# A change to a kernel

A Trainium2 kernel in raw Bass. Each change is traced through the code before it is run; then its result is given, and at the end why.

## The inputs

From the reference program:

~~~python
kernel_name = 'mk_recurrent_d1_jaxref_r8_cbadb0'
_drawn_inputs = setup_inputs
def setup_inputs(seed: int=0):
    np.random.seed(seed)
    _w = jnp.asarray
    def _L0_attn_setup():
        import jax, jax.numpy as jnp
        import numpy as np
        import math
        D_MODEL = 128
        D_QUERY = 64
        key = jax.random.key(seed)
        k1, k2, k3, k4 = jax.random.split(key, 4)
        X = jax.random.normal(k1, (4, 512, D_MODEL), dtype=jnp.float32)
        Wq = jax.random.normal(k2, (D_MODEL, D_QUERY), dtype=jnp.float32) * (1.0 / math.sqrt(D_MODEL))
        Wk = jax.random.normal(k3, (D_MODEL, D_QUERY), dtype=jnp.float32) * (1.0 / math.sqrt(D_MODEL))
        Wv = jax.random.normal(k4, (D_MODEL, D_MODEL), dtype=jnp.float32) * (1.0 / math.sqrt(D_MODEL))
        return {'X': X, 'Wq': Wq, 'Wk': Wk, 'Wv': Wv}
    _L0_attn_in = _L0_attn_setup()
    def _L0_ffn_setup():
        import jax, jax.numpy as jnp
        import numpy as np
        D = 128
        H = 512
        E = 8
        B, N = (2, 256)
        key = jax.random.key(seed)
        ks = jax.random.split(key, 5)
        x = jax.random.normal(ks[0], (B, N, D), dtype=jnp.float32)
        W1 = jax.random.normal(ks[1], (E, D, H), dtype=jnp.float32) / np.sqrt(D)
        W2 = jax.random.normal(ks[2], (E, H, D), dtype=jnp.float32) / np.sqrt(H)
        Wg = jax.random.normal(ks[3], (D, E), dtype=jnp.float32) / np.sqrt(D)
        bg = jax.random.normal(ks[4], (E,), dtype=jnp.float32) * 0.01
        return {'x': x, 'W1': W1, 'W2': W2, 'Wg': Wg, 'bg': bg}
    _L0_ffn_in = _L0_ffn_setup()
    _d = {'L0_attn_X': _L0_attn_in['X'], 'L0_attn_Wq': _L0_attn_in['Wq'], 'L0_attn_Wk': _L0_attn_in['Wk'], 'L0_attn_Wv': _L0_attn_in['Wv'], 'L0_ffn_W1': _L0_ffn_in['W1'], 'L0_ffn_W2': _L0_ffn_in['W2'], 'L0_ffn_Wg': _L0_ffn_in['Wg'], 'L0_ffn_bg': _L0_ffn_in['bg']}
    _x0 = _d['L0_attn_X']
    _d['L0_attn_X'] = jax.random.normal(jax.random.fold_in(jax.random.key(seed), 1), (32, 256, 128), dtype=_x0.dtype)
    del _x0
    return _d
def setup_inputs(seed=0):
    import zlib
    import numpy as np
    out = dict(_drawn_inputs(seed))
    spreads = {}
    factors = {'L0_ffn_bg': 6.415}
    for name, (base, spread) in spreads.items():
        noise = np.random.default_rng([zlib.crc32(name.encode()), seed]).standard_normal(out[name].shape)
        drawn = base * np.exp(spread * noise) if base else spread * noise
        out[name] = jnp.asarray(drawn.astype(out[name].dtype))
    for name, factor in factors.items():
        out[name] = (out[name] * factor).astype(out[name].dtype)
    return out
~~~

## The kernel

This version passes the check below.

~~~python
from contextlib import ExitStack
import concourse.bass as bass
from concourse import mybir
P = 128
ALU = mybir.AluOpType
ACT = mybir.ActivationFunctionType
F32 = mybir.dt.float32
F16 = mybir.dt.float16
I32 = mybir.dt.int32
AX = mybir.AxisListType
EPS = 1e-5
BIG = 3.0e38
XN_SCALE = 1024.0
W_TOP = 16384.0
def pipeline(eng, count, unroll, warm, stages):
    last = count + max(lag for lag, _ in stages)
    lo = -(-warm // unroll) * unroll
    turns = max(0, (count - lo) // unroll)
    hi = lo + turns * unroll
    def peeled(s):
        for lag, step in stages:
            k = s - lag
            if 0 <= k < count:
                step(k, k // unroll, k % unroll, k)
    for s in range(min(lo, last) if turns else last):
        peeled(s)
    if turns:
        with eng.Fori(0, turns) as t:
            for j in range(unroll):
                for lag, step in stages:
                    k = lo + j - lag
                    step(t * unroll + k, t + k // unroll, k % unroll, k)
        for s in range(hi, last):
            peeled(s)
def routed_block(nc, X, Wq, Wk, Wv, W1, W2, Wg, bg, out):
    B, T, D = X.shape
    DQ = Wq.shape[1]
    E, _, H = W1.shape
    TOKENS = B * T
    NT = TOKENS // P
    TB = T // P
    GROUP = 4
    NG = NT // GROUP
    HC = H // P
    SLOTS = NT + E - 1
    NPAD = SLOTS - NT
    ROW = 3 * D + 1
    VW = D + E
    assert D == P and TB == 2 and H == 4 * P
    x_tiles = X.rearrange("b (h p) d -> p (b h) d", p=P)
    out_rows = out.rearrange("b t d -> (b t) d")
    w1_dram = W1.rearrange("e d h -> d e h")
    w2_dram = W2.rearrange("e (c p) d -> p (e c) d", p=P)
    bg_row = bg.rearrange("(o e) -> o e", o=1)
    buf = nc.dram_tensor("sorted_rows", (SLOTS * P, ROW), F32, kind="Internal").ap()
    ctx = ExitStack()
    with ctx:
        def sb(name, shape, dt=F32):
            return ctx.enter_context(nc.sbuf_tensor(name, shape, dt))
        def sem(name):
            return ctx.enter_context(nc.semaphore(name))
        x_all = sb("x_all", [P, NT * D])
        xn_all = sb("xn_all", [P, NT * D])
        xnT_all = sb("xnT_all", [P, NT * P])
        v_all = sb("v_all", [P, NT * VW])
        w1_all = sb("w1_all", [P, E * H])
        w1_hi = sb("w1_hi", [P, E * H], F16)
        w1_lo = sb("w1_lo", [P, E * H], F16)
        w2_all = sb("w2_all", [P, E * H])
        wvg = sb("wvg", [P, VW])
        wq_sb = sb("wq_sb", [P, DQ])
        wk_sb = sb("wk_sb", [P, DQ])
        wqT = sb("wqT", [DQ, P])
        wkT = sb("wkT", [DQ, P])
        a_sb = sb("a_sb", [P, P])
        bg_sb = sb("bg_sb", [P, E])
        ident = sb("ident", [P, P])
        mask = sb("mask", [P, 2 * P])
        stats = sb("stats", [P, 2, GROUP, 6])
        moments = sb("moments", [P, 4, GROUP, 2])
        var_eps = sb("var_eps", [P, 4, GROUP])
        rstd = sb("rstd", [P, 4, GROUP])
        neg_half = sb("neg_half", [P, GROUP])
        xn_ring = sb("xn_ring", [P, 2, GROUP * D])
        xnT_ring = sb("xnT_ring", [P, 2, GROUP * P])
        logits = xn_ring[:, 0, 0:NT * E]
        RC = 4
        C_WORDS = RC * (ROW + D) + 2 * H
        taken = [0]
        def in_x_all(*shape):
            size = 1
            for n in shape:
                size *= n
            view = x_all[:, taken[0]:taken[0] + size]
            taken[0] += size
            if len(shape) == 2:
                return view.rearrange("p (a b) -> p a b", a=shape[0])
            return view
        first_key = sb("first_key", [P, E])
        best = sb("best", [P, NT])
        is_best = in_x_all(NT, E)
        chosen = in_x_all(E, NT)
        running = in_x_all(E, NT)
        zeros = in_x_all(E * NT)
        row_tot = sb("row_tot", [P, E])
        before = sb("before", [P, E])
        below = sb("below", [P, P])
        ones = sb("ones", [P, P])
        total = sb("total", [P, E])
        total_i = sb("total_i", [P, E], I32)
        tiles_i = sb("tiles_i", [P, E], I32)
        tiles = sb("tiles", [P, E])
        tiles_end = sb("tiles_end", [P, E])
        base = sb("base", [P, E])
        cum_total = sb("cum_total", [P, E])
        pads_before = sb("pads_before", [P, E])
        offset = sb("offset", [P, E])
        pos_f = sb("pos_f", [P, NT])
        ids = sb("ids", [P, NT, 2], I32)
        tile_no = sb("tile_no", [P, SLOTS])
        tile_ge = in_x_all(SLOTS, E)
        expert_f = sb("expert_f", [P, SLOTS])
        expert_i = sb("expert_i", [P, SLOTS], I32)
        pad_no = sb("pad_no", [P, NPAD])
        pad_ge = sb("pad_ge", [P, NPAD, E])
        pad_f = sb("pad_f", [P, NPAD])
        pad_i = sb("pad_i", [P, NPAD], I32)
        pad_row = sb("pad_row", [P, ROW])
        w_absmax = sb("w_absmax", [P, 1])
        w_top = sb("w_top", [P, 1])
        w_pow = sb("w_pow", [P, 1])
        w_recip = sb("w_recip", [P, 1])
        w_scale = sb("w_scale", [P, 1])
        h_scale = sb("h_scale", [P, 1])
        taken[0] = C_WORDS
        RB = 4
        y_sb = in_x_all(2, T)
        masked = in_x_all(2, 3 * P)
        neg_max = sb("neg_max", [P, 2, TB])
        probs = sb("probs", [P, 2, 3 * P])
        prob_sum = sb("prob_sum", [P, 4, TB])
        inv_sum = sb("inv_sum", [P, 2, TB])
        probsT = sb("probsT", [P, 2, 3 * P])
        rows = in_x_all(RB * TB, ROW + 1)
        taken[0] = 0
        tile_in = in_x_all(RC, ROW)
        xs_hi = sb("xs_hi", [P, 2, P], F16)
        xs_lo = sb("xs_lo", [P, 2, P], F16)
        hidden = in_x_all(2, H)
        tanh_y = sb("tanh_y", [P, 2, D])
        y_gate = sb("y_gate", [P, 2, D])
        y_att = sb("y_att", [P, 2, D])
        tile_out = in_x_all(RC, D)
        bank = [ctx.enter_context(nc.psum_tensor(f"bank{i}", [P, 512], F32)) for i in range(8)]
        w_loaded = sem("w_loaded")
        w1_loaded = sem("w1_loaded")
        w2_loaded = sem("w2_loaded")
        x_loaded = [sem(f"x_loaded{i}") for i in range(4)]
        const_step = sem("const_step")
        consts_ready = sem("consts_ready")
        wT_done = sem("wT_done")
        wT_copied = sem("wT_copied")
        a_done = sem("a_done")
        a_ready = sem("a_ready")
        stats_done = sem("stats_done")
        moments_ready = sem("moments_ready")
        eps_added = sem("eps_added")
        rstd_ready = sem("rstd_ready")
        xn_ready = sem("xn_ready")
        xn_stored = sem("xn_stored")
        xnT_done = sem("xnT_done")
        xnT_ready = sem("xnT_ready")
        xnT_stored = sem("xnT_stored")
        v_done = sem("v_done")
        v_ready = sem("v_ready")
        route_step = sem("route_step")
        counts_in = sem("counts_in")
        counts_done = sem("counts_done")
        places_ready = sem("places_ready")
        experts_ready = sem("experts_ready")
        pads_ready = sem("pads_ready")
        scale_ready = sem("scale_ready")
        w_split = sem("w_split")
        hi_ready = sem("hi_ready")
        y_done = sem("y_done")
        y_ready = sem("y_ready")
        scores_done = sem("scores_done")
        masked_ready = sem("masked_ready")
        probs_ready = sem("probs_ready")
        probsT_done = sem("probsT_done")
        probsT_ready = sem("probsT_ready")
        att_done = sem("att_done")
        inv_ready = sem("inv_ready")
        row_x = [sem(f"row_x{i}") for i in range(RB)]
        row_xn = sem("row_xn")
        row_ids = sem("row_ids")
        row_att = sem("row_att")
        row_sent = [sem(f"row_sent{i}") for i in range(RB)]
        pads_sent = sem("pads_sent")
        in_loaded = [sem(f"in_loaded{i}") for i in range(RC)]
        xsT_done = sem("xsT_done")
        xs_hi_ready = sem("xs_hi_ready")
        xs_lo_ready = sem("xs_lo_ready")
        up_done = sem("up_done")
        hidden_ready = sem("hidden_ready")
        down_done = sem("down_done")
        tanh_ready = sem("tanh_ready")
        gate_ready = sem("gate_ready")
        gated_ready = sem("gated_ready")
        out_ready = sem("out_ready")
        out_sent = [sem(f"out_sent{i}") for i in range(RC)]
        def steady(eng, *waits):
            counts = [n if isinstance(n, int) else eng.to_reg(n) for _, n in waits]
            eng.wait_ge(consts_ready, 3)
            for (s, _), n in zip(waits, counts):
                eng.wait_ge(s, n)
        block = ctx.enter_context(nc.Block())
        @block.sync
        def _(sp):
            def load_x(g, turn, slot, least):
                if least >= 4:
                    sp.wait_ge(x_loaded[slot], 16 * turn)
                sp.dma_start(x_all[:, bass.ds(g * (GROUP * D), GROUP * D)],
                             x_tiles[:, bass.ds(g * GROUP, GROUP), :]).then_inc(x_loaded[slot], 16)
            def load_row_x(i, turn, slot, least):
                if least >= RB:
                    sp.wait_ge(row_sent[slot], 16 * TB * turn)
                sp.dma_start(rows[:, slot * TB:(slot + 1) * TB, 0:D],
                             x_tiles[:, bass.ds(i * TB, TB), :]).then_inc(row_x[slot], 16)
            def load_tile(k, turn, slot, least):
                if least >= RC:
                    sp.wait_ge(out_sent[slot], 16 * turn)
                sp.dma_start(tile_in[:, slot, :], buf[bass.ds(k * P, P), :]).then_inc(in_loaded[slot], 16)
            for g in range(2):
                load_x(g, 0, g, 0)
            sp.dma_start(wvg[:, 0:D], Wv).then_inc(w_loaded, 16)
            sp.dma_start(wvg[:, D:VW], Wg).then_inc(w_loaded, 16)
            sp.dma_start(wq_sb[:, :], Wq).then_inc(w_loaded, 16)
            sp.dma_start(wk_sb[:, :], Wk).then_inc(w_loaded, 16)
            sp.dma_start(bg_sb[:, :], bg_row.partition_broadcast(P)).then_inc(w_loaded, 16)
            for g in range(2, 4):
                load_x(g, 0, g, 0)
            with sp.Fori(1, NG // 4) as t:
                for j in range(4):
                    load_x(t * 4 + j, t, j, 4)
            sp.dma_start(w1_all[:, :].rearrange("p (e h) -> p e h", e=E), w1_dram).then_inc(w1_loaded, 16)
            sp.dma_start(w2_all[:, :].rearrange("p (c d) -> p c d", d=D), w2_dram).then_inc(w2_loaded, 16)
            sp.wait_ge(xn_ready, NG)
            pipeline(sp, B, RB, RB, [(0, load_row_x)])
            sp.wait_ge(pads_sent, 16 * NPAD)
            for slot in range(RB):
                sp.wait_ge(row_sent[slot], 16 * TB * (B // RB))
            pipeline(sp, SLOTS, RC, RC, [(0, load_tile)])
            for slot in range(RC):
                sp.wait_ge(out_sent[slot], 16 * len(range(slot, SLOTS, RC)))
        @block.gpsimd
        def _(pool):
            pool.memset(neg_half[:, :], -0.5)
            pool.memset(ones[:, :], 1.0)
            pool.memset(ident[:, :], 0.0).then_inc(const_step, 1)
            pool.memset(mask[:, :], 0.0).then_inc(const_step, 1)
            pool.memset(below[:, :], 1.0).then_inc(const_step, 1)
            pool.wait_ge(const_step, 3)
            pool.affine_select(out=ident[:, :], in_=ident[:, :], compare_op=ALU.not_equal, fill=1.0,
                               base=0, pattern=[[-1, P]], channel_multiplier=1).then_inc(consts_ready, 1)
            pool.affine_select(out=mask[:, P:2 * P], in_=mask[:, P:2 * P], compare_op=ALU.is_ge, fill=-BIG,
                               base=0, pattern=[[-1, P]], channel_multiplier=1).then_inc(consts_ready, 1)
            pool.affine_select(out=below[:, :], in_=below[:, :], compare_op=ALU.is_gt, fill=0.0,
                               base=0, pattern=[[1, P]], channel_multiplier=-1).then_inc(consts_ready, 1)
            def rstd_of(g, turn, slot, least):
                steady(pool, (moments_ready, g + 1))
                pool.tensor_scalar(var_eps[:, slot, :], moments[:, slot, :, 1], EPS, None,
                                   ALU.add).then_inc(eps_added, 1)
                pool.wait_ge(eps_added, g + 1)
                pool.tensor_tensor(rstd[:, slot, :], var_eps[:, slot, :], neg_half[:, :],
                                   ALU.pow).then_inc(rstd_ready, 1)
            def store(g, turn, slot, least):
                pool.wait_ge(xn_ready, g + 1)
                pool.tensor_copy(xn_all[:, bass.ds(g * (GROUP * D), GROUP * D)],
                                 xn_ring[:, slot % 2, :]).then_inc(xn_stored, 1)
                pool.wait_ge(xnT_ready, g + 1)
                pool.tensor_copy(xnT_all[:, bass.ds(g * (GROUP * P), GROUP * P)],
                                 xnT_ring[:, slot % 2, :]).then_inc(xnT_stored, 1)
            pool.wait_ge(consts_ready, 3)
            pipeline(pool, NG, 4, 4, [(0, rstd_of), (2, store)])
            pool.iota(ids[:, :, 0], pattern=[[P, NT]], base=0, channel_multiplier=1).then_inc(consts_ready, 1)
            pool.memset(zeros[:, :], 0.0)
            pool.memset(pad_row[:, 0:3 * D], 0.0)
            pool.memset(pad_row[:, 3 * D:ROW].bitcast(I32), TOKENS)
            for e in range(E):
                pool.memset(first_key[:, e:e + 1], float(E - e))
            pool.iota(pad_no[:, :], pattern=[[P, NPAD]], base=0, channel_multiplier=1,
                      allow_small_or_imprecise_dtypes=True)
            pool.iota(tile_no[:, :], pattern=[[1, SLOTS]], base=0, channel_multiplier=0,
                      allow_small_or_imprecise_dtypes=True).then_inc(consts_ready, 1)
            pool.wait_ge(pads_ready, 1)
            for m in range(NPAD):
                pool.indirect_dma_start(out=buf[:, :], in_=pad_row[:, :], in_offset=None,
                                        out_offset=bass.IndirectOffsetOnAxis(ap=pad_i[:, m:m + 1], axis=0),
                                        bounds_check=SLOTS * P - 1,
                                        oob_is_err=False).then_inc(pads_sent, 16)
            def send(i, turn, slot, least):
                steady(pool, (row_x[slot], 16 * (turn + 1)), (row_xn, i + 1), (row_ids, i + 1),
                       (row_att, i + 1))
                for h in range(TB):
                    r = rows[:, slot * TB + h, :]
                    pool.indirect_dma_start(
                        out=buf[:, :], in_=r[:, 0:ROW], in_offset=None,
                        out_offset=bass.IndirectOffsetOnAxis(ap=r[:, ROW:ROW + 1].bitcast(I32), axis=0),
                        bounds_check=SLOTS * P - 1, oob_is_err=False).then_inc(row_sent[slot], 16)
            pipeline(pool, B, RB, RB, [(0, send)])
            def send_out(k, turn, slot, least):
                steady(pool, (out_ready, k + 1))
                pool.indirect_dma_start(
                    out=out_rows, in_=tile_out[:, slot, :], in_offset=None,
                    out_offset=bass.IndirectOffsetOnAxis(
                        ap=tile_in[:, slot, 3 * D:ROW].bitcast(I32), axis=0),
                    bounds_check=TOKENS - 1, oob_is_err=False).then_inc(out_sent[slot], 16)
            pipeline(pool, SLOTS, RC, RC, [(0, send_out)])
        @block.scalar
        def _(act):
            act.wait_ge(wT_done, 2)
            act.copy(wqT[:, :], bank[7][0:DQ, 0:P]).then_inc(wT_copied, 1)
            act.copy(wkT[:, :], bank[7][0:DQ, P:2 * P]).then_inc(wT_copied, 1)
            act.wait_ge(a_done, 1)
            act.copy(a_sb[:, :], bank[7][:, 2 * P:3 * P]).then_inc(a_ready, 1)
            def xnT_out(g, turn, slot, least):
                act.wait_ge(xnT_done, g + 1)
                if least >= 2:
                    act.wait_ge(v_done, g - 1)
                    act.wait_ge(xnT_stored, g - 1)
                act.copy(xnT_ring[:, slot % 2, :], bank[slot % 2][:, :]).then_inc(xnT_ready, 1)
            def v_out(g, turn, slot, least):
                act.wait_ge(v_done, g + 1)
                for h in range(2):
                    last = act.copy(v_all[:, bass.ds(g * (GROUP * VW) + h * 2 * VW, 2 * VW)],
                                    bank[2 + 2 * (slot % 2) + h][:, 0:2 * VW])
                last.then_inc(v_ready, 1)
            pipeline(act, NG, 4, 4, [(0, xnT_out), (1, v_out)])
            act.wait_ge(scale_ready, 1)
            def y_out(i, turn, slot, least):
                act.wait_ge(y_done, i + 1)
                if least >= 2:
                    act.wait_ge(scores_done, i - 1)
                act.copy(y_sb[:, slot % 2, :],
                         bank[6 + slot % 2][:, 0:T]).then_inc(y_ready, 1)
            def softmax(i, turn, slot, least):
                s = slot % 2
                act.wait_ge(masked_ready, i + 1)
                if least >= 2:
                    act.wait_ge(probsT_done, i - 1)
                if least >= 4:
                    act.wait_ge(inv_ready, i - 3)
                act.activation(probs[:, s, 0:P], masked[:, s, 0:P], ACT.Exp, bias=neg_max[:, s, 0:1],
                               scale=-1.0, accum_out=prob_sum[:, slot, 0:1])
                act.activation(probs[:, s, P:3 * P], masked[:, s, P:3 * P], ACT.Exp, bias=neg_max[:, s, 1:2],
                               scale=-1.0, accum_out=prob_sum[:, slot, 1:2]).then_inc(probs_ready, 1)
            def rest(i, turn, slot, least):
                if least >= RB:
                    act.wait_ge(row_sent[slot], 16 * TB * turn)
                act.copy(rows[:, slot * TB:(slot + 1) * TB, D:2 * D],
                         xn_all[:, bass.ds(i * (TB * D), TB * D)].rearrange("p (n d) -> p n d", d=D)
                         ).then_inc(row_xn, 1)
                act.activation(w1_hi[:, bass.ds(i * P, P)], w1_all[:, bass.ds(i * P, P)], ACT.Copy,
                               scale=w_scale[:, 0:1]).then_inc(hi_ready, 1)
            pipeline(act, B, 4, 8, [(0, y_out), (1, softmax), (2, rest)])
            def gelu(k, turn, slot, least):
                s = slot % 2
                act.wait_ge(up_done, k + 1)
                if least >= 2:
                    act.wait_ge(down_done, k - 1)
                act.activation(hidden[:, s, :], bank[s][:, :], ACT.Gelu_apprx_tanh,
                               scale=h_scale[:, 0:1]).then_inc(hidden_ready, 1)
            def tanh(k, turn, slot, least):
                s = slot % 2
                act.wait_ge(down_done, k + 1)
                if least >= 2:
                    act.wait_ge(gate_ready, k - 1)
                act.activation(tanh_y[:, s, :], bank[2 + s][:, 0:D], ACT.Tanh,
                               scale=0.5).then_inc(tanh_ready, 1)
            pipeline(act, SLOTS, 4, 4, [(0, gelu), (1, tanh)])
        @block.vector
        def _(dve):
            def stats_of(g, turn, slot, least):
                dve.wait_ge(x_loaded[slot], 16 * (turn + 1))
                if least >= 2:
                    dve.wait_ge(moments_ready, g - 1)
                for j in range(GROUP):
                    last = dve.bn_stats(stats[:, slot % 2, j, :],
                                        x_all[:, bass.ds(g * (GROUP * D) + j * D, D)])
                last.then_inc(stats_done, 1)
                if least >= 4:
                    dve.wait_ge(xn_ready, g - 3)
                    dve.wait_ge(eps_added, g - 3)
                steady(dve, (stats_done, g + 1))
                for j in range(GROUP):
                    last = dve.bn_aggr(moments[:, slot, j, :], stats[:, slot % 2, j, :])
                last.then_inc(moments_ready, 1)
            def normalise(g, turn, slot, least):
                dve.wait_ge(rstd_ready, g + 1)
                dve.wait_ge(moments_ready, g + 1)
                if least >= 2:
                    dve.wait_ge(xnT_done, g - 1)
                    dve.wait_ge(xn_stored, g - 1)
                for j in range(GROUP):
                    last = dve.tensor_scalar(xn_ring[:, slot % 2, j * D:(j + 1) * D],
                                             x_all[:, bass.ds(g * (GROUP * D) + j * D, D)],
                                             moments[:, slot, j, 0:1], rstd[:, slot, j:j + 1],
                                             ALU.subtract, ALU.mult)
                last.then_inc(xn_ready, 1)
            dve.wait_ge(consts_ready, 3)
            pipeline(dve, NG, 4, 4, [(0, stats_of), (1, normalise)])
            steps = [0]
            def then(ins):
                steps[0] += 1
                ins.then_inc(route_step, 1)
                dve.wait_ge(route_step, steps[0])
            lg = logits.rearrange("p (n e) -> p n e", e=E)
            chosen_flat = chosen[:, :, :].rearrange("p e n -> p (e n)")
            running_flat = running[:, :, :].rearrange("p e n -> p (e n)")
            by_tile = chosen[:, :, :].rearrange("p e n -> p n e")
            run_by_tile = running[:, :, :].rearrange("p e n -> p n e")
            dve.wait_ge(v_ready, NG)
            dve.wait_ge(xn_stored, NG)
            dve.wait_ge(consts_ready, 5)
            dve.wait_ge(w_loaded, 80)
            then(dve.tensor_tensor(lg, v_all[:, :].rearrange("p (n v) -> p n v", v=VW)[:, :, D:VW],
                                   bg_sb[:, None, :].broadcast_to([P, NT, E]), ALU.add))
            then(dve.tensor_reduce(best[:, :], lg, AX.X, ALU.max))
            then(dve.tensor_tensor(is_best[:, :, :], lg, best[:, :, None].broadcast_to([P, NT, E]), ALU.is_ge))
            then(dve.tensor_tensor(is_best[:, :, :], is_best[:, :, :],
                                   first_key[:, None, :].broadcast_to([P, NT, E]), ALU.mult))
            then(dve.tensor_reduce(best[:, :], is_best[:, :, :], AX.X, ALU.max))
            then(dve.tensor_tensor(by_tile, first_key[:, None, :].broadcast_to([P, NT, E]),
                                   best[:, :, None].broadcast_to([P, NT, E]), ALU.is_equal))
            then(dve.tensor_tensor_scan(running_flat, zeros[:, :], chosen_flat, 0.0, ALU.add, ALU.add))
            dve.memset(before[:, 0:1], 0.0)
            then(dve.tensor_copy(before[:, 1:E], running[:, 0:E - 1, NT - 1]))
            then(dve.tensor_tensor(row_tot[:, :], running[:, :, NT - 1], before[:, :], ALU.subtract))
            dve.engine_nop().then_inc(counts_in, 1)
            dve.wait_ge(counts_done, 1)
            lower = bank[5][:, 0:E]
            then(dve.tensor_copy(total[:, :], bank[5][:, E:2 * E]))
            then(dve.tensor_scalar(total_i[:, :], total[:, :], float(P - 1), None, ALU.add))
            then(dve.tensor_scalar(tiles_i[:, :], total_i[:, :], 7, None, ALU.arith_shift_right))
            then(dve.tensor_copy(tiles[:, :], tiles_i[:, :]))
            then(dve.tensor_tensor_scan(tiles_end[:, :], zeros[:, 0:E], tiles[:, :], 0.0, ALU.add, ALU.add))
            then(dve.tensor_tensor(base[:, :], tiles_end[:, :], tiles[:, :], ALU.subtract))
            then(dve.tensor_scalar(base[:, :], base[:, :], float(P), None, ALU.mult))
            then(dve.tensor_tensor(offset[:, :], base[:, :], before[:, :], ALU.subtract))
            then(dve.scalar_tensor_tensor(offset[:, :], offset[:, :], -1.0, lower, ALU.add, ALU.add))
            then(dve.tensor_tensor(run_by_tile, run_by_tile, offset[:, None, :].broadcast_to([P, NT, E]), ALU.add))
            then(dve.tensor_tensor(running_flat, running_flat, chosen_flat, ALU.mult))
            then(dve.tensor_reduce(pos_f[:, :], run_by_tile, AX.X, ALU.add))
            dve.tensor_copy(ids[:, :, 1], pos_f[:, :]).then_inc(places_ready, 1)
            then(dve.tensor_tensor_scan(cum_total[:, :], zeros[:, 0:E], total[:, :], 0.0, ALU.add, ALU.add))
            then(dve.tensor_tensor(cum_total[:, :], cum_total[:, :], total[:, :], ALU.subtract))
            then(dve.tensor_tensor(pads_before[:, :], base[:, :], cum_total[:, :], ALU.subtract))
            then(dve.tensor_tensor(pad_ge[:, :, :], pad_no[:, :, None].broadcast_to([P, NPAD, E]),
                                   pads_before[:, None, :].broadcast_to([P, NPAD, E]), ALU.is_ge))
            then(dve.tensor_tensor(pad_ge[:, :, :], pad_ge[:, :, :],
                                   total[:, None, :].broadcast_to([P, NPAD, E]), ALU.mult))
            then(dve.tensor_reduce(pad_f[:, :], pad_ge[:, :, :], AX.X, ALU.add))
            dve.tensor_tensor(pad_i[:, :], pad_f[:, :], pad_no[:, :], ALU.add).then_inc(pads_ready, 1)
            then(dve.tensor_tensor(tile_ge[:, :, :], tile_no[:, :, None].broadcast_to([P, SLOTS, E]),
                                   tiles_end[:, None, :].broadcast_to([P, SLOTS, E]), ALU.is_ge))
            then(dve.tensor_reduce(expert_f[:, :], tile_ge[:, :, :], AX.X, ALU.add))
            dve.tensor_scalar(expert_i[:, :], expert_f[:, :], float(E - 1), None,
                              ALU.min).then_inc(experts_ready, 1)
            dve.wait_ge(w1_loaded, 16)
            then(dve.tensor_reduce(w_absmax[:, :], w1_all[:, :], AX.X, ALU.max, apply_absolute_value=True))
            dve.engine_nop().then_inc(counts_in, 1)
            dve.wait_ge(counts_done, 2)
            then(dve.tensor_reduce(w_top[:, :], bank[5][:, 0:P], AX.X, ALU.max))
            then(dve.tensor_scalar(w_top[:, :], w_top[:, :], 1e-30, None, ALU.max))
            then(dve.tensor_scalar(w_pow[:, :].bitcast(I32), w_top[:, :].bitcast(I32), 0x7F800000, None,
                                   ALU.bitwise_and))
            then(dve.reciprocal(w_recip[:, :], w_pow[:, :]))
            then(dve.tensor_scalar(h_scale[:, :], w_pow[:, :], 1.0 / (W_TOP * XN_SCALE), None, ALU.mult))
            dve.tensor_scalar(w_scale[:, :], w_recip[:, :], W_TOP, None, ALU.mult).then_inc(scale_ready, 1)
            dve.wait_ge(scale_ready, 1)
            dve.wait_ge(places_ready, 1)
            def mask_max(i, turn, slot, least):
                s = slot % 2
                if least >= 2:
                    dve.wait_ge(probs_ready, i - 1)
                steady(dve, (scores_done, i + 1))
                dve.tensor_tensor_reduce(masked[:, s, 0:P], bank[s][:, 0:P], mask[:, P:2 * P],
                                         -(DQ ** -0.5), BIG, ALU.add, ALU.min, neg_max[:, s, 0:1])
                dve.tensor_tensor_reduce(masked[:, s, P:3 * P], bank[s][:, P:3 * P], mask[:, :],
                                         -(DQ ** -0.5), BIG, ALU.add, ALU.min,
                                         neg_max[:, s, 1:2]).then_inc(masked_ready, 1)
            def probsT_out(i, turn, slot, least):
                s = slot % 2
                dve.wait_ge(probsT_done, i + 1)
                if least >= 2:
                    dve.wait_ge(att_done, i - 1)
                dve.tensor_copy(probsT[:, s, :], bank[2 + s][:, 0:3 * P]).then_inc(probsT_ready, 1)
            def att_out(i, turn, slot, least):
                s = slot % 2
                dve.wait_ge(probs_ready, i + 1)
                if least >= 2:
                    dve.wait_ge(row_att, i - 1)
                dve.reciprocal(inv_sum[:, s, :], prob_sum[:, slot, :]).then_inc(inv_ready, 1)
                dve.wait_ge(hi_ready, i + 1)
                dve.scalar_tensor_tensor(w1_lo[:, bass.ds(i * P, P)], w1_all[:, bass.ds(i * P, P)],
                                         w_scale[:, 0:1], w1_hi[:, bass.ds(i * P, P)], ALU.mult,
                                         ALU.subtract).then_inc(w_split, 1)
                if least >= RB:
                    dve.wait_ge(row_sent[slot], 16 * TB * turn)
                r = rows[:, slot * TB:(slot + 1) * TB, :]
                dve.tensor_copy(r[:, :, 3 * D:3 * D + 2].bitcast(I32),
                                ids[:, bass.ds(i * TB, TB), :]).then_inc(row_ids, 1)
                dve.wait_ge(att_done, i + 1)
                dve.wait_ge(inv_ready, i + 1)
                dve.tensor_tensor(r[:, :, 2 * D:3 * D],
                                  bank[4 + s][:, 0:T].rearrange("p (n d) -> p n d", d=D),
                                  inv_sum[:, s, :, None].broadcast_to([P, TB, D]),
                                  ALU.mult).then_inc(row_att, 1)
            pipeline(dve, B, 4, 8, [(0, mask_max), (1, probsT_out), (2, att_out)])
            def split_xs(k, turn, slot, least):
                s = slot % 2
                dve.wait_ge(xsT_done, k + 1)
                if least >= 2:
                    dve.wait_ge(up_done, k - 1)
                xsT = bank[4 + s][:, 0:P]
                dve.tensor_scalar(xs_hi[:, s, :], xsT, XN_SCALE, None, ALU.mult).then_inc(xs_hi_ready, 1)
                dve.wait_ge(xs_hi_ready, k + 1)
                dve.scalar_tensor_tensor(xs_lo[:, s, :], xsT, XN_SCALE, xs_hi[:, s, :], ALU.mult,
                                         ALU.subtract).then_inc(xs_lo_ready, 1)
            def combine(k, turn, slot, least):
                s = slot % 2
                dve.wait_ge(tanh_ready, k + 1)
                if least >= 2:
                    dve.wait_ge(gated_ready, k - 1)
                dve.scalar_tensor_tensor(y_gate[:, s, :], tanh_y[:, s, :], 1.0,
                                         bank[2 + s][:, 0:D], ALU.add,
                                         ALU.mult).then_inc(gate_ready, 1)
                dve.wait_ge(gate_ready, k + 1)
                if least >= 2:
                    dve.wait_ge(out_ready, k - 1)
                dve.tensor_tensor(y_att[:, s, :], y_gate[:, s, :], tile_in[:, slot, 2 * D:3 * D],
                                  ALU.mult).then_inc(gated_ready, 1)
                dve.wait_ge(gated_ready, k + 1)
                if least >= RC:
                    dve.wait_ge(out_sent[slot], 16 * turn)
                dve.scalar_tensor_tensor(tile_out[:, slot, :], y_att[:, s, :], 0.5, tile_in[:, slot, 0:D],
                                         ALU.mult, ALU.add).then_inc(out_ready, 1)
            pipeline(dve, SLOTS, 4, 8, [(0, split_xs), (3, combine)])
        @block.tensor
        def _(pe):
            pe.wait_ge(consts_ready, 3)
            pe.wait_ge(w_loaded, 80)
            pe.transpose(bank[7][0:DQ, 0:P], wq_sb[:, :], ident[:, :]).then_inc(wT_done, 1)
            pe.transpose(bank[7][0:DQ, P:2 * P], wk_sb[:, :], ident[:, :]).then_inc(wT_done, 1)
            pe.wait_ge(wT_copied, 2)
            pe.matmul(bank[7][:, 2 * P:3 * P], wqT[:, :], wkT[:, :], start=True, stop=True).then_inc(a_done, 1)
            def xnT_of(g, turn, slot, least):
                pe.wait_ge(xn_ready, g + 1)
                if least >= 2:
                    pe.wait_ge(xnT_ready, g - 1)
                for j in range(GROUP):
                    last = pe.transpose(bank[slot % 2][:, j * P:(j + 1) * P],
                                        xn_ring[:, slot % 2, j * D:(j + 1) * D], ident[:, :])
                last.then_inc(xnT_done, 1)
            def v_of(g, turn, slot, least):
                pe.wait_ge(xnT_ready, g + 1)
                if least >= 2:
                    pe.wait_ge(v_ready, g - 1)
                for j in range(GROUP):
                    b = bank[2 + 2 * (slot % 2) + j // 2]
                    last = pe.matmul(b[:, (j % 2) * VW:(j % 2 + 1) * VW],
                                     xnT_ring[:, slot % 2, j * P:(j + 1) * P], wvg[:, :],
                                     start=True, stop=True)
                last.then_inc(v_done, 1)
            pipeline(pe, NG, 4, 4, [(0, xnT_of), (1, v_of)])
            pe.wait_ge(a_ready, 1)
            pe.wait_ge(counts_in, 1)
            pe.matmul(bank[5][:, 0:E], below[:, :], row_tot[:, :], start=True, stop=True)
            pe.matmul(bank[5][:, E:2 * E], ones[:, :], row_tot[:, :], start=True,
                      stop=True).then_inc(counts_done, 1)
            pe.wait_ge(counts_in, 2)
            pe.matmul(bank[5][:, 0:P], w_absmax[:, 0:1].broadcast_to([P, P]), ident[:, :], start=True,
                      stop=True).then_inc(counts_done, 1)
            pe.wait_ge(v_ready, NG)
            pe.wait_ge(xnT_stored, NG)
            def y_of(i, turn, slot, least):
                if least >= 2:
                    pe.wait_ge(y_ready, i - 1)
                pe.matmul(bank[6 + slot % 2][:, 0:T], a_sb[:, :],
                          xnT_all[:, bass.ds(i * T, T)], start=True, stop=True).then_inc(y_done, 1)
            def scores_of(i, turn, slot, least):
                s = slot % 2
                pe.wait_ge(y_ready, i + 1)
                if least >= 2:
                    pe.wait_ge(masked_ready, i - 1)
                pe.matmul(bank[s][:, 0:P], y_sb[:, s, 0:P], xnT_all[:, bass.ds(i * T, P)],
                          start=True, stop=True)
                pe.matmul(bank[s][:, P:3 * P], y_sb[:, s, P:2 * P], xnT_all[:, bass.ds(i * T, T)],
                          start=True, stop=True).then_inc(scores_done, 1)
            def probsT_of(i, turn, slot, least):
                s = slot % 2
                pe.wait_ge(probs_ready, i + 1)
                if least >= 2:
                    pe.wait_ge(probsT_ready, i - 1)
                for j in range(3):
                    last = pe.transpose(bank[2 + s][:, j * P:(j + 1) * P], probs[:, s, j * P:(j + 1) * P],
                                        ident[:, :])
                last.then_inc(probsT_done, 1)
            def att_of(i, turn, slot, least):
                s = slot % 2
                pe.wait_ge(probsT_ready, i + 1)
                if least >= 2:
                    pe.wait_ge(row_att, i - 1)
                o = bank[4 + s][:, 0:T]
                v0, v1 = (v_all[:, bass.ds(i * (TB * VW) + h * VW, D)] for h in range(TB))
                pe.matmul(o[:, 0:D], probsT[:, s, 0:P], v0, start=True, stop=True)
                pe.matmul(o[:, D:2 * D], probsT[:, s, P:2 * P], v0, start=True, stop=False)
                pe.matmul(o[:, D:2 * D], probsT[:, s, 2 * P:3 * P], v1, start=False,
                          stop=True).then_inc(att_done, 1)
            pipeline(pe, B, 4, 8, [(0, y_of), (1, scores_of), (2, probsT_of), (3, att_of)])
            pe.wait_ge(experts_ready, 1)
            pe.wait_ge(w_split, B)
            pe.wait_ge(w2_loaded, 16)
            def xsT_of(k, turn, slot, least):
                s = slot % 2
                pe.wait_ge(in_loaded[slot], 16 * (turn + 1))
                if least >= 2:
                    pe.wait_ge(xs_lo_ready, k - 1)
                pe.transpose(bank[4 + s][:, 0:P], tile_in[:, slot, D:2 * D],
                             ident[:, :]).then_inc(xsT_done, 1)
            def up(k, turn, slot, least):
                e = pe.value_load(expert_i[0:1, bass.ds(k, 1)], min_val=0, max_val=E - 1)
                s = slot % 2
                pe.wait_ge(xs_lo_ready, k + 1)
                if least >= 2:
                    pe.wait_ge(hidden_ready, k - 1)
                for c in range(HC):
                    h = bank[s][:, c * P:(c + 1) * P]
                    hi = w1_hi[:, bass.ds(e * H + c * P, P)]
                    lo = w1_lo[:, bass.ds(e * H + c * P, P)]
                    pe.matmul(h, hi, xs_hi[:, s, :], start=True, stop=False)
                    pe.matmul(h, hi, xs_lo[:, s, :], start=False, stop=False)
                    last = pe.matmul(h, lo, xs_hi[:, s, :], start=False, stop=True)
                last.then_inc(up_done, 1)
            def down(k, turn, slot, least):
                e = pe.value_load(expert_i[0:1, bass.ds(k, 1)], min_val=0, max_val=E - 1)
                s = slot % 2
                pe.wait_ge(hidden_ready, k + 1)
                if least >= 2:
                    pe.wait_ge(gate_ready, k - 1)
                for c in range(HC):
                    last = pe.matmul(bank[2 + s][:, 0:D], hidden[:, s, c * P:(c + 1) * P],
                                     w2_all[:, bass.ds(e * H + c * P, P)], start=(c == 0),
                                     stop=(c == HC - 1))
                last.then_inc(down_done, 1)
            pipeline(pe, SLOTS, 4, 4, [(0, xsT_of), (1, up), (2, down)])
_INS = ['L0_attn_X', 'L0_attn_Wq', 'L0_attn_Wk', 'L0_attn_Wv', 'L0_ffn_W1', 'L0_ffn_W2', 'L0_ffn_Wg', 'L0_ffn_bg']
_OUT = ((32, 256, 128), 'float32')
def kernel(**inputs):
    import numpy as _np
    import concourse.bacc as _bacc
    from concourse import mybir as _mybir
    from concourse.bass_utils import run_bass_kernel_spmd as _run
    nc = _bacc.Bacc("TRN2", target_bir_lowering=False, num_devices=1)
    arrays, args = {}, []
    for name in _INS:
        a = _np.ascontiguousarray(inputs[name])
        arrays[f"in_{name}_dram"] = a
        args.append(nc.dram_tensor(f"in_{name}_dram", a.shape, _mybir.dt.from_np(a.dtype), kind="ExternalInput").ap())
    shape, dtype = _OUT
    args.append(nc.dram_tensor("out_dram", shape, _mybir.dt.from_np(_np.dtype(dtype)), kind="ExternalOutput").ap())
    routed_block(nc, *args)
    r = _run(nc, [arrays], core_ids=[0])
    return r.results[0]["out_dram"]
~~~

## The check

Each version is built for the chip and then run in the instruction-level simulator with its race detector on. The run must end, and the outputs must be finite and agree with the reference within bounds. A version can fail by a data race, a semaphore race, a deadlock, NaN or inf, wrong values, a read of memory that it has not written, or a refusal by the build. The simulator fills memory that was never written with NaN and refuses most reads of bytes that still belong to an earlier tile.

## Change 1, to the kernel above

~~~diff
--- before.py
+++ after.py
@@ -84,8 +84,6 @@
         xn_ring = sb("xn_ring", [P, 2, GROUP * D])
         xnT_ring = sb("xnT_ring", [P, 2, GROUP * P])
         logits = xn_ring[:, 0, 0:NT * E]
-        RC = 4
-        C_WORDS = RC * (ROW + D) + 2 * H
         taken = [0]
         def in_x_all(*shape):
             size = 1
@@ -101,7 +99,7 @@
         is_best = in_x_all(NT, E)
         chosen = in_x_all(E, NT)
         running = in_x_all(E, NT)
-        zeros = in_x_all(E * NT)
+        zeros = sb("zeros", [P, E * NT])
         row_tot = sb("row_tot", [P, E])
         before = sb("before", [P, E])
         below = sb("below", [P, P])
@@ -126,15 +124,14 @@
         pad_f = sb("pad_f", [P, NPAD])
         pad_i = sb("pad_i", [P, NPAD], I32)
         pad_row = sb("pad_row", [P, ROW])
-        w_absmax = sb("w_absmax", [P, 1])
+        w_sum = sb("w_sum", [P, 1])
         w_top = sb("w_top", [P, 1])
         w_pow = sb("w_pow", [P, 1])
         w_recip = sb("w_recip", [P, 1])
         w_scale = sb("w_scale", [P, 1])
         h_scale = sb("h_scale", [P, 1])
-        taken[0] = C_WORDS
         RB = 4
-        y_sb = in_x_all(2, T)
+        y_sb = sb("y_sb", [P, 2, T])
         masked = in_x_all(2, 3 * P)
         neg_max = sb("neg_max", [P, 2, TB])
         probs = sb("probs", [P, 2, 3 * P])
@@ -143,13 +140,14 @@
         probsT = sb("probsT", [P, 2, 3 * P])
         rows = in_x_all(RB * TB, ROW + 1)
         taken[0] = 0
+        RC = 8
         tile_in = in_x_all(RC, ROW)
         xs_hi = sb("xs_hi", [P, 2, P], F16)
         xs_lo = sb("xs_lo", [P, 2, P], F16)
         hidden = in_x_all(2, H)
-        tanh_y = sb("tanh_y", [P, 2, D])
-        y_gate = sb("y_gate", [P, 2, D])
-        y_att = sb("y_att", [P, 2, D])
+        tanh_y = in_x_all(2, D)
+        y_gate = in_x_all(2, D)
+        y_att = in_x_all(2, D)
         tile_out = in_x_all(RC, D)
         bank = [ctx.enter_context(nc.psum_tensor(f"bank{i}", [P, 512], F32)) for i in range(8)]
         w_loaded = sem("w_loaded")
@@ -167,7 +165,7 @@
         eps_added = sem("eps_added")
         rstd_ready = sem("rstd_ready")
         xn_ready = sem("xn_ready")
-        xn_stored = sem("xn_stored")
+        xn_stored = [sem(f"xn_stored{i}") for i in range(2)]
         xnT_done = sem("xnT_done")
         xnT_ready = sem("xnT_ready")
         xnT_stored = sem("xnT_stored")
@@ -179,6 +177,7 @@
         places_ready = sem("places_ready")
         experts_ready = sem("experts_ready")
         pads_ready = sem("pads_ready")
+        w_summed = sem("w_summed")
         scale_ready = sem("scale_ready")
         w_split = sem("w_split")
         hi_ready = sem("hi_ready")
@@ -231,6 +230,13 @@
                 if least >= RC:
                     sp.wait_ge(out_sent[slot], 16 * turn)
                 sp.dma_start(tile_in[:, slot, :], buf[bass.ds(k * P, P), :]).then_inc(in_loaded[slot], 16)
+            def load_rest(g, turn, slot, least):
+                if least >= 2:
+                    load_x(g, turn, slot, least)
+            def store_xn(g, turn, slot, least):
+                sp.wait_ge(xn_ready, g + 1)
+                sp.dma_start(xn_all[:, bass.ds(g * (GROUP * D), GROUP * D)],
+                             xn_ring[:, slot % 2, :]).then_inc(xn_stored[slot % 2], 16)
             for g in range(2):
                 load_x(g, 0, g, 0)
             sp.dma_start(wvg[:, 0:D], Wv).then_inc(w_loaded, 16)
@@ -238,13 +244,7 @@
             sp.dma_start(wq_sb[:, :], Wq).then_inc(w_loaded, 16)
             sp.dma_start(wk_sb[:, :], Wk).then_inc(w_loaded, 16)
             sp.dma_start(bg_sb[:, :], bg_row.partition_broadcast(P)).then_inc(w_loaded, 16)
-            for g in range(2, 4):
-                load_x(g, 0, g, 0)
-            with sp.Fori(1, NG // 4) as t:
-                for j in range(4):
-                    load_x(t * 4 + j, t, j, 4)
-            sp.dma_start(w1_all[:, :].rearrange("p (e h) -> p e h", e=E), w1_dram).then_inc(w1_loaded, 16)
-            sp.dma_start(w2_all[:, :].rearrange("p (c d) -> p c d", d=D), w2_dram).then_inc(w2_loaded, 16)
+            pipeline(sp, NG, 4, 4, [(0, load_rest), (4, store_xn)])
             sp.wait_ge(xn_ready, NG)
             pipeline(sp, B, RB, RB, [(0, load_row_x)])
             sp.wait_ge(pads_sent, 16 * NPAD)
@@ -267,22 +267,6 @@
                                base=0, pattern=[[-1, P]], channel_multiplier=1).then_inc(consts_ready, 1)
             pool.affine_select(out=below[:, :], in_=below[:, :], compare_op=ALU.is_gt, fill=0.0,
                                base=0, pattern=[[1, P]], channel_multiplier=-1).then_inc(consts_ready, 1)
-            def rstd_of(g, turn, slot, least):
-                steady(pool, (moments_ready, g + 1))
-                pool.tensor_scalar(var_eps[:, slot, :], moments[:, slot, :, 1], EPS, None,
-                                   ALU.add).then_inc(eps_added, 1)
-                pool.wait_ge(eps_added, g + 1)
-                pool.tensor_tensor(rstd[:, slot, :], var_eps[:, slot, :], neg_half[:, :],
-                                   ALU.pow).then_inc(rstd_ready, 1)
-            def store(g, turn, slot, least):
-                pool.wait_ge(xn_ready, g + 1)
-                pool.tensor_copy(xn_all[:, bass.ds(g * (GROUP * D), GROUP * D)],
-                                 xn_ring[:, slot % 2, :]).then_inc(xn_stored, 1)
-                pool.wait_ge(xnT_ready, g + 1)
-                pool.tensor_copy(xnT_all[:, bass.ds(g * (GROUP * P), GROUP * P)],
-                                 xnT_ring[:, slot % 2, :]).then_inc(xnT_stored, 1)
-            pool.wait_ge(consts_ready, 3)
-            pipeline(pool, NG, 4, 4, [(0, rstd_of), (2, store)])
             pool.iota(ids[:, :, 0], pattern=[[P, NT]], base=0, channel_multiplier=1).then_inc(consts_ready, 1)
             pool.memset(zeros[:, :], 0.0)
             pool.memset(pad_row[:, 0:3 * D], 0.0)
@@ -293,6 +277,15 @@
                       allow_small_or_imprecise_dtypes=True)
             pool.iota(tile_no[:, :], pattern=[[1, SLOTS]], base=0, channel_multiplier=0,
                       allow_small_or_imprecise_dtypes=True).then_inc(consts_ready, 1)
+            def rstd_of(g, turn, slot, least):
+                steady(pool, (moments_ready, g + 1))
+                pool.tensor_scalar(var_eps[:, slot, :], moments[:, slot, :, 1], EPS, None,
+                                   ALU.add).then_inc(eps_added, 1)
+                pool.wait_ge(eps_added, g + 1)
+                pool.tensor_tensor(rstd[:, slot, :], var_eps[:, slot, :], neg_half[:, :],
+                                   ALU.pow).then_inc(rstd_ready, 1)
+            pool.wait_ge(consts_ready, 3)
+            pipeline(pool, NG, 4, 4, [(0, rstd_of)])
             pool.wait_ge(pads_ready, 1)
             for m in range(NPAD):
                 pool.indirect_dma_start(out=buf[:, :], in_=pad_row[:, :], in_offset=None,
@@ -324,12 +317,15 @@
             act.copy(wkT[:, :], bank[7][0:DQ, P:2 * P]).then_inc(wT_copied, 1)
             act.wait_ge(a_done, 1)
             act.copy(a_sb[:, :], bank[7][:, 2 * P:3 * P]).then_inc(a_ready, 1)
+            act.dma_start(w1_all[:, :].rearrange("p (e h) -> p e h", e=E), w1_dram).then_inc(w1_loaded, 16)
+            act.dma_start(w2_all[:, :].rearrange("p (c d) -> p c d", d=D), w2_dram).then_inc(w2_loaded, 16)
             def xnT_out(g, turn, slot, least):
                 act.wait_ge(xnT_done, g + 1)
                 if least >= 2:
                     act.wait_ge(v_done, g - 1)
-                    act.wait_ge(xnT_stored, g - 1)
                 act.copy(xnT_ring[:, slot % 2, :], bank[slot % 2][:, :]).then_inc(xnT_ready, 1)
+                act.copy(xnT_all[:, bass.ds(g * (GROUP * P), GROUP * P)],
+                         bank[slot % 2][:, :]).then_inc(xnT_stored, 1)
             def v_out(g, turn, slot, least):
                 act.wait_ge(v_done, g + 1)
                 for h in range(2):
@@ -337,6 +333,8 @@
                                     bank[2 + 2 * (slot % 2) + h][:, 0:2 * VW])
                 last.then_inc(v_ready, 1)
             pipeline(act, NG, 4, 4, [(0, xnT_out), (1, v_out)])
+            act.wait_ge(w1_loaded, 16)
+            act.activation(w1_lo[:, :], w1_all[:, :], ACT.Abs, accum_out=w_sum[:, 0:1]).then_inc(w_summed, 1)
             act.wait_ge(scale_ready, 1)
             def y_out(i, turn, slot, least):
                 act.wait_ge(y_done, i + 1)
@@ -401,7 +399,7 @@
                 dve.wait_ge(moments_ready, g + 1)
                 if least >= 2:
                     dve.wait_ge(xnT_done, g - 1)
-                    dve.wait_ge(xn_stored, g - 1)
+                    dve.wait_ge(xn_stored[slot % 2], 8 * (g - slot % 2))
                 for j in range(GROUP):
                     last = dve.tensor_scalar(xn_ring[:, slot % 2, j * D:(j + 1) * D],
                                              x_all[:, bass.ds(g * (GROUP * D) + j * D, D)],
@@ -421,7 +419,8 @@
             by_tile = chosen[:, :, :].rearrange("p e n -> p n e")
             run_by_tile = running[:, :, :].rearrange("p e n -> p n e")
             dve.wait_ge(v_ready, NG)
-            dve.wait_ge(xn_stored, NG)
+            dve.wait_ge(xn_stored[0], 16 * NG // 2)
+            dve.wait_ge(xn_stored[1], 16 * NG // 2)
             dve.wait_ge(consts_ready, 5)
             dve.wait_ge(w_loaded, 80)
             then(dve.tensor_tensor(lg, v_all[:, :].rearrange("p (n v) -> p n v", v=VW)[:, :, D:VW],
@@ -467,11 +466,8 @@
             then(dve.tensor_reduce(expert_f[:, :], tile_ge[:, :, :], AX.X, ALU.add))
             dve.tensor_scalar(expert_i[:, :], expert_f[:, :], float(E - 1), None,
                               ALU.min).then_inc(experts_ready, 1)
-            dve.wait_ge(w1_loaded, 16)
-            then(dve.tensor_reduce(w_absmax[:, :], w1_all[:, :], AX.X, ALU.max, apply_absolute_value=True))
-            dve.engine_nop().then_inc(counts_in, 1)
             dve.wait_ge(counts_done, 2)
-            then(dve.tensor_reduce(w_top[:, :], bank[5][:, 0:P], AX.X, ALU.max))
+            then(dve.tensor_reduce(w_top[:, :], bank[4][:, 0:P], AX.X, ALU.max))
             then(dve.tensor_scalar(w_top[:, :], w_top[:, :], 1e-30, None, ALU.max))
             then(dve.tensor_scalar(w_pow[:, :].bitcast(I32), w_top[:, :].bitcast(I32), 0x7F800000, None,
                                    ALU.bitwise_and))
@@ -546,7 +542,7 @@
                     dve.wait_ge(out_sent[slot], 16 * turn)
                 dve.scalar_tensor_tensor(tile_out[:, slot, :], y_att[:, s, :], 0.5, tile_in[:, slot, 0:D],
                                          ALU.mult, ALU.add).then_inc(out_ready, 1)
-            pipeline(dve, SLOTS, 4, 8, [(0, split_xs), (3, combine)])
+            pipeline(dve, SLOTS, RC, RC + 3, [(0, split_xs), (3, combine)])
         @block.tensor
         def _(pe):
             pe.wait_ge(consts_ready, 3)
@@ -558,7 +554,7 @@
             def xnT_of(g, turn, slot, least):
                 pe.wait_ge(xn_ready, g + 1)
                 if least >= 2:
-                    pe.wait_ge(xnT_ready, g - 1)
+                    pe.wait_ge(xnT_stored, g - 1)
                 for j in range(GROUP):
                     last = pe.transpose(bank[slot % 2][:, j * P:(j + 1) * P],
                                         xn_ring[:, slot % 2, j * D:(j + 1) * D], ident[:, :])
@@ -579,8 +575,8 @@
             pe.matmul(bank[5][:, 0:E], below[:, :], row_tot[:, :], start=True, stop=True)
             pe.matmul(bank[5][:, E:2 * E], ones[:, :], row_tot[:, :], start=True,
                       stop=True).then_inc(counts_done, 1)
-            pe.wait_ge(counts_in, 2)
-            pe.matmul(bank[5][:, 0:P], w_absmax[:, 0:1].broadcast_to([P, P]), ident[:, :], start=True,
+            pe.wait_ge(w_summed, 1)
+            pe.matmul(bank[4][:, 0:P], w_sum[:, 0:1].broadcast_to([P, P]), ident[:, :], start=True,
                       stop=True).then_inc(counts_done, 1)
             pe.wait_ge(v_ready, NG)
             pe.wait_ge(xnT_stored, NG)
@@ -654,7 +650,7 @@
                                      w2_all[:, bass.ds(e * H + c * P, P)], start=(c == 0),
                                      stop=(c == HC - 1))
                 last.then_inc(down_done, 1)
-            pipeline(pe, SLOTS, 4, 4, [(0, xsT_of), (1, up), (2, down)])
+            pipeline(pe, SLOTS, RC, 4, [(0, xsT_of), (1, up), (2, down)])
 _INS = ['L0_attn_X', 'L0_attn_Wq', 'L0_attn_Wk', 'L0_attn_Wv', 'L0_ffn_W1', 'L0_ffn_W2', 'L0_ffn_Wg', 'L0_ffn_bg']
 _OUT = ((32, 256, 128), 'float32')
 def kernel(**inputs):
~~~

### Trace

1. Diff in order.
   - Allocation: `RC` goes 4 to 8, `C_WORDS` is dropped, and `zeros` and `y_sb` get their own tensors. `w_absmax` becomes `w_sum`; `tanh_y`, `y_gate` and `y_att` move into `x_all`.
   - Semaphores: `xn_stored` becomes two, counted by 16; `w_summed` is new.
   - SP: `load_rest` and `store_xn` form one pipeline; the W1/W2 loads leave.
   - Pool: `store` is removed and constants come before `rstd_of`.
   - ACT: W1/W2 loads, a second copy into `xnT_all`, and an `Abs` pass with `accum_out=w_sum`.
   - DVE: new `xn_stored` waits; the absmax reduce and second `counts_in` are gone; `bank[4]` is read; expert pipeline unroll 8, warm 11.
   - PE: `xnT_of` waits `xnT_stored`; `w_sum` matmul into `bank[4]`; unroll 8, warm 4.

2. Layout of `x_all` (8192 words).
   - NT=64, E=8, SLOTS=71, ROW=385. Routing phase: `is_best` 0-512, `chosen` to 1024, `running` to 1536, `tile_ge` (568) to 2104, `masked` (768) to 2872, `rows` (8*386) to 5960.
   - Expert phase from 0: `tile_in` (8*385) to 3080, `hidden` to 4104, `tanh_y` 4360, `y_gate` 4616, `y_att` 4872, `tile_out` 5896. Both fit.

3. Does `tile_in` now overwrite live `masked` or `rows`?
   - It overlaps both. SP waits `row_sent[slot], 16 * TB * (B // RB)` = 256 on each of four slots, so all 64 row scatters have landed.
   - Each scatter waited `row_att` i+1, which follows `att_done`, `probs_ready` and the last `masked` read. The DVE routing reads are earlier still.
   - `hidden`, `tanh_y`, `y_gate`, `y_att` and `tile_out` are written only downstream of `in_loaded`, so the same gate covers them.

4. Do row loads hit `x_all` too early? They start at word 2872 after `sp.wait_ge(xn_ready, NG)`, hence after all `normalise` and stats reads. They are disjoint from 0-2872, where DVE may still be routing.

5. SBUF bytes per partition.
   - Large arrays: 3*32768 + 34816 + 16384 + 8192 + 8192 + 16384 = 182272.
   - Weights, constants, statistics and rings: 12816, giving 195088.
   - Routing tensors with `zeros` 2048 and `pad_row` 1540: 7204, giving 202292.
   - `y_sb` 2048, `probs` and `probsT` 6144, `xs_hi`/`xs_lo` 1024, small ones 64: 9280, giving 211572.
   - Rounding small tensors to 32 bytes adds about 270: near 211840. The Trainium skill page on SBUF gives 224 KiB less 16 KiB of descriptor scratch, 212992. It fits by about 1.1 KiB; growth over the passing kernel is 1 KiB.

6. SP pipeline, NG=16, unroll 4, warm 4: lo=4, turns=3, hi=16, last=20.
   - Peeled s=0..3: g=0,1 are skipped, g=2,3 load with no wait. t=0, j=0: load g=4 waits `x_loaded[0]` >= 16, then `store_xn` g=0 waits `xn_ready` 1. t=2, j=3: load 15, store 11. Tail: stores 12..15.
   - Can store 0 block something it needs? `normalise(0)` needs x tiles 0 and 1 and `rstd_of(0)`, all issued. `normalise(g+2)` needs store g, which is behind only load g+4 and older stores. No cycle.

7. New `xn_stored` counts: `8 * (g - slot % 2)`.
   - g=2: 16 on [0], store 0. g=3: 8*2=16 on [1], store 1. g=9: 64, stores 1,3,5,7. g=15: 112, seven stores. Final: `16 * NG // 2` = 128 each, eight stores.
   - Can two stores on one semaphore fill each other's count? Store 2 waits `xn_ready` 3, which follows `normalise(2)`, which waited `xn_stored[0]` >= 16. One is in flight at a time.

8. `xn_all` readers: `rest` on ACT follows `scale_ready`, which DVE increments after both 128 waits. `logits` overlays `xn_ring` slot 0 and is written after those waits and `v_ready` NG.

9. Pool reorder.
   - `consts_ready` 4 and 5 now may come early. Can a wait for 3 be met without the third `affine_select`? All five increments come from Pool in queue order. Each Q7 core takes its shares in order and completion needs all eight, so the third cannot be overtaken.
   - `neg_half` precedes these, and `steady` waits 3 before `pow`. `zeros`, `first_key`, `pad_no` and `tile_no` are covered by DVE's wait for 5.
   - Waits lost with `store`: `xn_ready` and `xnT_ready`, which guarded only its own copies.

10. ACT transpose path.
   - `xnT_out` copies `bank[slot % 2]` twice; PE may rewrite the bank only after `pe.wait_ge(xnT_stored, g - 1)`, incremented by the later copy. g=2 waits 1.
   - `xnT_ring` reuse is held by `v_done` g-1. The dropped ACT wait on `xnT_stored` guarded Pool's ring read, now absent. PE reads `xnT_all` after `xnT_stored` NG.

11. `w_sum` path.
   - ACT waits `w1_loaded` 16, writes |w1| to `w1_lo` as junk and the fp32 sum to `w_sum`. PE waits `w_summed`, multiplies, and DVE waits `counts_done` 2. Thus DVE's later `w1_all` reads and `w1_lo` writes are ordered, though its own `w1_loaded` wait is gone.
   - `Abs` is in every table set according to the Trainium skill's ScalarE page. SBUF operands and 4096 elements are legal.

12. Is a sum wrong where a maximum stood?
   - out[m,n] = `w_sum[n]`, roughly 4096*0.07 = 290, so `w_pow` is 256 and `w_scale` 64 rather than 65536. Scaled weights reach about 30, so fp16 cannot overflow.
   - Near 4 to 8 the hi step is 2^-8; the residual is below 2^-9 and stored to at worst about 2^-25. Relative error is around 1e-8.
   - `h_scale` uses the same `w_pow`, so the scaling cancels exactly.

13. Banks.
   - The matmul into `bank[4]` may run while DVE reads `bank[5]`; the banks differ. Earlier `bank[4]` reads by `v_out` precede `w_summed`.
   - `att_of(0)` rewrites `bank[4]` after `probsT_ready` 1, behind DVE's `w_top` read. `counts_done` may be 2 when DVE waits for 1; PE completes in order, so the first pair is done.

14. Expert pipelines.
   - SP and Pool: unroll 8, lo=8, turns=7, hi=64. k=8: turn 1, slot 0, wait `out_sent[0]` 16.
   - DVE: lo=16, turns=6, hi=64, last=74. First loop combine k=13: turn 1, slot 5, `least` 13, wait 16. k=70: slot 6, turn 8, wait 128. `least` 8 in the peeled part waits 16.
   - PE: lo=8, turns=7; xsT k=8 waits `in_loaded[0]` 32, `up` k=7 is slot 7. k=70 is the last.
   - ACT keeps unroll 4 and uses only `slot % 2`, the same parity. Final SP waits use `len(range(slot, 71, 8))`, nine for slots 0-6, eight for slot 7.
   - PE's loop now holds 16 `value_load`s; register allocation is not printed.

15. Weighing. No access was left unordered and every count matches. The riskiest new access is `tile_in` over `rows`, closed by the four `row_sent` waits of 256. Residual risk is the 1.1 KiB of space, and the builder's view of the `Abs` pass and extra registers. A pass is forecast.

Verdict before the run: it passes the check (chance of passing: 82 in 100).

### Result

The version passed the check.

## Why change 1 passed

A near version read memory that it had not written, or went out of bounds:

~~~text
RuntimeError: Attempt to read data for sbuf tensor zeros (id: 32) accessed memory that's uninitialized
~~~

From that version to this one:

~~~diff
--- before.py
+++ after.py
@@ -269,4 +269,5 @@
                                base=0, pattern=[[1, P]], channel_multiplier=-1).then_inc(consts_ready, 1)
             pool.iota(ids[:, :, 0], pattern=[[P, NT]], base=0, channel_multiplier=1).then_inc(consts_ready, 1)
+            pool.memset(zeros[:, :], 0.0)
             pool.memset(pad_row[:, 0:3 * D], 0.0)
             pool.memset(pad_row[:, 3 * D:ROW].bitcast(I32), TOKENS)
~~~

`zeros` is the place where the near version broke. The change takes it out of `x_all`, with `zeros = sb("zeros", [P, E * NT])`, so no x load ever writes those bytes. Its only writer is `pool.memset(zeros[:, :], 0.0)`. The first reader is DVE's `tensor_tensor_scan(running_flat, zeros[:, :], chosen_flat, ...)`; the scans for `tiles_end` and `cum_total` read it later.

The near version differs only by lacking that memset, and its message names tensor `zeros` as uninitialized. The first scan is likely the read that stopped it, since the message names no instruction. The deciding rule comes from the check and the message: memory that a scan like this one reads must be written before it is read.

In the passing version the memset stands on Pool before the `tile_no` iota, which gives `consts_ready` its fifth increment. DVE executes `dve.wait_ge(consts_ready, 5)` before the scans. All five increments come from Pool. The Trainium skill's GPSIMD page says completion needs all eight cores and that each core moves to its next instruction only after its share, so the fifth increment covers the memset.

The kernel before the change had the same memset, placed after the Pool pipeline. There `zeros` lay over `x_all`; without a memset the scan would have met old x values (not run).

The wider overlay of `tile_in` on `rows` is held by SP's four `row_sent` waits of 256.

On a chip. No chip run of this version is shown, and a pass in the simulator leaves that open.

The trace in hindsight. The forecast was right. Step 9 decided it: it names `zeros` among the constants covered by DVE's wait for 5 and argues Pool's order. Step 3 closes the larger overlay.

Step 12 is false in "stored to at worst about 2^-25" and "Relative error is around 1e-8". A residual just below 2^-9 has an fp16 step of 2^-20, so its rounding error reaches 2^-21; against a weight of 4 that is 2^-23, about 1.2e-7.

Step 9 is false in "which guarded only its own copies". In the kernel before the change, the `xn_ready` waits in `store` also kept `pool.memset(zeros[:, :], 0.0)`, which then wrote into `x_all`, behind the last x reads. Moving `zeros` to its own tensor is what makes that loss harmless.

The result settles step 15's doubts about space, the `Abs` pass and registers: the build accepted all three. The register doubt in step 14 rested on builder code that is not printed.

To carry over. When a scratch constant moves out of a shared overlay into its own tensor, or its writer is reordered, find the instruction that fills it and check that the reader's wait counts an increment carried by that write, by a later compute instruction (where the write is itself compute) or an explicit drain on the same engine, or by an engine that had already waited for such an increment.
